# Deeper prefetch in the expert loop: a fourth gather buffer laid over the `blank` constant tile, a ninth list buffer, and lists and gathers issued one unit earlier

A Trainium2 kernel in raw Bass, reviewed for correctness before it was run.

## The reference

~~~python
import numpy as np
import jax
import jax.numpy as jnp
def _softmax(x, axis=-1):
    return jax.nn.softmax(x, axis=axis)
def _gelu(x):
    return jax.nn.gelu(x, approximate=True)
def _silu(x):
    return jax.nn.silu(x)
def _sigmoid(x):
    return jax.nn.sigmoid(x)
def _layernorm(x, axis=-1, eps=1e-05):
    m = jnp.mean(x, axis=axis, keepdims=True)
    v = jnp.var(x, axis=axis, keepdims=True)
    return (x - m) / jnp.sqrt(v + eps)
def _scatter_add(tgt, idx, src, axis=0):
    return tgt.at[idx].add(src)
def _segment_sum(src, seg, n):
    return jax.ops.segment_sum(src, seg, n)
kernel_name = 'mk_xattn_ffn_d1_seqx_r4_f8a158'
def setup_inputs(seed: int=0):
    np.random.seed(seed)
    _w = jnp.asarray
    def _rec_inputs():
        import jax
        import jax.numpy as jnp
        _rk = jax.random.key(seed)
        x = -0.000125 + 0.9999 * jax.random.normal(jax.random.fold_in(_rk, 1), (16, 112, 512), jnp.float32)
        _lenS = 112 - jax.random.randint(jax.random.fold_in(_rk, 7), (16,), 0, max(1, 112 // 4) + 1, jnp.int32)
        _lenS2 = 375 - jax.random.randint(jax.random.fold_in(_rk, 8), (16,), 0, max(1, 375 // 4) + 1, jnp.int32)
        _ctx_2048P = jax.random.normal(jax.random.fold_in(_rk, 11), (16, 16, 512), jnp.float32)
        _ctx_2048c = jax.random.dirichlet(jax.random.fold_in(_rk, 511), 0.3 * jnp.ones((16,), jnp.float32), (16, 375))
        _ctx_2048t = jnp.einsum('bsk,bkd->bsd', _ctx_2048c, _ctx_2048P)
        _ctx_2048t = _ctx_2048t * jax.lax.rsqrt(jnp.mean(jnp.square(_ctx_2048t)) + 1e-12) * 0.953939
        ctx_2048 = -0.000514642 + 1.00011 * (_ctx_2048t + 0.3 * jax.random.normal(jax.random.fold_in(_rk, 611), (16, 375, 512), jnp.float32))
        _validS = jnp.arange(112)[None, :] < _lenS[:, None]
        _validS2 = jnp.arange(375)[None, :] < _lenS2[:, None]
        _causal = jnp.tril(jnp.ones((112, 112), dtype=bool))
        mask_BxS2_bk0 = jnp.logical_not(jnp.broadcast_to(_validS2[:, :], (16, 375)))
        return (x, ctx_2048, mask_BxS2_bk0)
    x, ctx_2048, mask_BxS2_bk0 = _rec_inputs()
    def _L0_xattn_setup():
        import jax, jax.numpy as jnp
        import numpy as np
        key = jax.random.key(seed)
        k1, k2, k3 = jax.random.split(key, 3)
        B, S, D, M = (8, 512, 512, 128)
        hidden_states = jax.random.normal(k1, (B, S, D), dtype=jnp.float32)
        memory_tokens = jax.random.normal(k2, (B, M, D), dtype=jnp.float32)
        memory_mask = jax.random.randint(k3, (B, M), 0, 2).astype(jnp.bool_)
        return {'hidden_states': hidden_states, 'memory_tokens': memory_tokens, 'memory_mask': memory_mask}
    _L0_xattn_all = _L0_xattn_setup()
    _L0_xattn_in = {k: v for k, v in _L0_xattn_all.items() if k in ()}
    del _L0_xattn_all
    def _L0_ffn_setup():
        import jax, jax.numpy as jnp
        import numpy as np
        from jax import lax
        E = 64
        TOP_K = 8
        SEL_K = 4
        THRESH = 0.5
        H = 512
        F_INT = 192
        B, S = (1, 512)
        key = jax.random.key(seed)
        k0, k1, k2, k3, k4 = jax.random.split(key, 5)
        return {'hidden_states': jax.random.normal(k0, (B, S, H), jnp.float32), 'gate_weight': jax.random.normal(k1, (E, H), jnp.float32) * 0.02, 'gate_up_proj': jax.random.normal(k2, (E, 2 * F_INT, H), jnp.float32) * 0.02, 'down_proj': jax.random.normal(k3, (E, H, F_INT), jnp.float32) * 0.02, 'similarity': jax.random.uniform(k4, (E, E), jnp.float32)}
    _L0_ffn_all = _L0_ffn_setup()
    _L0_ffn_in = {k: v for k, v in _L0_ffn_all.items() if k in ('gate_weight', 'gate_up_proj', 'down_proj', 'similarity')}
    del _L0_ffn_all
    return {'x': x, 'ctx_2048': ctx_2048, 'mask_BxS2_bk0': mask_BxS2_bk0, 'L0_ffn_gate_weight': _L0_ffn_in['gate_weight'], 'L0_ffn_gate_up_proj': _L0_ffn_in['gate_up_proj'], 'L0_ffn_down_proj': _L0_ffn_in['down_proj'], 'L0_ffn_similarity': _L0_ffn_in['similarity']}
def reference(x, ctx_2048, mask_BxS2_bk0, L0_ffn_gate_weight, L0_ffn_gate_up_proj, L0_ffn_down_proj, L0_ffn_similarity):
    import jax
    import jax.numpy as jnp
    def _L0_xattn_ref(hidden_states, memory_tokens, memory_mask):
        import jax, jax.numpy as jnp
        import numpy as np
        B, S, D = hidden_states.shape
        scale = 1.0 / jnp.sqrt(jnp.asarray(D, hidden_states.dtype))
        scores = jnp.einsum('bsd,bmd->bsm', hidden_states, memory_tokens) * scale
        neg_inf = jnp.asarray(-1e+30, scores.dtype)
        scores = jnp.where(memory_mask[:, None, :], scores, neg_inf)
        attn = jax.nn.softmax(scores, axis=-1)
        readout = jnp.einsum('bsm,bmd->bsd', attn, memory_tokens)
        valid_b = jnp.any(memory_mask, axis=-1)
        out = jnp.where(valid_b[:, None, None], readout, jnp.zeros_like(readout))
        return out
    def _L0_ffn_ref(hidden_states, gate_weight, gate_up_proj, down_proj, similarity):
        import jax, jax.numpy as jnp
        import numpy as np
        from jax import lax
        E = 64
        TOP_K = 8
        SEL_K = 4
        THRESH = 0.5
        H = 512
        F_INT = 192
        B, S = (1, 512)
        b, s, h = hidden_states.shape
        x = hidden_states.reshape(-1, h)
        logits = x @ gate_weight.T
        probs = jax.nn.softmax(logits.astype(jnp.float32), axis=-1).astype(logits.dtype)
        top_val, top_idx = lax.top_k(probs, TOP_K)
        top_val = top_val / jnp.clip(top_val.sum(-1, keepdims=True), 1e-12)
        sim = similarity.astype(jnp.float32)
        diag = jnp.arange(E)
        sim = sim.at[diag, diag].set(1.0)
        primary_mask = jnp.zeros((E,), bool).at[top_idx[:, :SEL_K].reshape(-1)].set(True)
        secondary_mask = jnp.zeros((E,), bool).at[top_idx[:, SEL_K:].reshape(-1)].set(True)
        cand = jnp.where(primary_mask[None, :], sim, -jnp.inf)
        best_primary = jnp.argmax(cand, axis=-1)
        best_sim = jnp.max(cand, axis=-1)
        replace = secondary_mask & ~primary_mask & (best_sim >= THRESH)
        mapping = jnp.where(replace, best_primary, jnp.arange(E))
        rerouted = mapping[top_idx]
        rerouted = rerouted.at[:, :SEL_K].set(top_idx[:, :SEL_K])
        flat_e = rerouted.reshape(-1)
        order = jnp.argsort(flat_e)
        tok = order // TOP_K
        xs = x[tok]
        group_sizes = jnp.zeros((E,), jnp.int32).at[flat_e].add(1)
        gu = lax.ragged_dot(xs, jnp.swapaxes(gate_up_proj, 1, 2), group_sizes)
        gate, up = jnp.split(gu, 2, axis=-1)
        hact = jax.nn.silu(gate) * up
        y = lax.ragged_dot(hact, jnp.swapaxes(down_proj, 1, 2), group_sizes)
        w = top_val.reshape(-1)[order]
        out = jnp.zeros_like(x).at[tok].add(y * w[:, None])
        return out.reshape(b, s, h)
    x = x + _L0_xattn_ref(_layernorm(x, axis=-1), ctx_2048, mask_BxS2_bk0)
    x = x + _L0_ffn_ref(_layernorm(x, axis=-1), L0_ffn_gate_weight, L0_ffn_gate_up_proj, L0_ffn_down_proj, L0_ffn_similarity)
    return x
_drawn_inputs = setup_inputs
def setup_inputs(seed=0):
    import zlib
    import numpy as np
    out = dict(_drawn_inputs(seed))
    spreads = {}
    factors = {'L0_ffn_gate_weight': 6.136, 'L0_ffn_gate_up_proj': 5.499, 'L0_ffn_down_proj': 5.502}
    for name, (base, spread) in spreads.items():
        noise = np.random.default_rng([zlib.crc32(name.encode()), seed]).standard_normal(out[name].shape)
        drawn = base * np.exp(spread * noise) if base else spread * noise
        out[name] = jnp.asarray(drawn.astype(out[name].dtype))
    for name, factor in factors.items():
        out[name] = (out[name] * factor).astype(out[name].dtype)
    return out
~~~

## The kernel before

This version passed the check below.

Parts that the change does not touch are left out, as marked.

~~~python
from contextlib import ExitStack
import concourse.bass as bass
from concourse import mybir
ALU = mybir.AluOpType
ACT = mybir.ActivationFunctionType
AX = mybir.AxisListType.X
F32 = mybir.dt.float32
F32R = mybir.dt.float32r
BF16 = mybir.dt.bfloat16
I32 = mybir.dt.int32
U32 = mybir.dt.uint32
U8 = mybir.dt.uint8
P = 128
B, T, D = 16, 112, 512
M, MK = 375, 3
MC = 128
MP = MK * MC
DK = D // P
E, TOPK, SELK = 64, 8, 4
THRESH = 0.5
F = 192
FR = F - P
TOK = B * T
LIST_PARTS = (2048, 16)
LIST = sum(LIST_PARTS)
FILLED = 1920
GROUPS = 5
LINE = 16
BLANKS = 128
PADS = 512
OVER = 128
PAD_LIST = E * LIST
ENTERS = T * TOPK // P
NSENT = TOPK - SELK
MAX_OVER = 128
OVER_STEPS = TOK // OVER
SIZES = [(2, 3, 128), (8, 3, 112), (7, 3, 96), (17, 2, 128), (16, 2, 112), (12, 2, 96), (1, 2, 80)]
RANKED = [(nt, m) for n, nt, m in SIZES for _ in range(n)]
STATIC = len(RANKED)
CAP_STEPS = []
_first = 0
for _i, (_n, _nt, _m) in enumerate(SIZES):
    _first += _n
    _next = SIZES[_i + 1][1] * SIZES[_i + 1][2] if _i + 1 < len(SIZES) else 0
    CAP_STEPS.append((_first, _nt * _m - _next))
TILES_BEFORE = [sum(nt for nt, m in RANKED[:u]) for u in range(STATIC + 1)]
SUM_TILES = [sum(nt for nt, m in RANKED[i::2]) for i in range(2)]
WIDE = max(nt * m for nt, m in RANKED)
RAW1, LISTS, XGS = 3, 8, 3
W1_PARTS = 3
W1_PART = DK * 2 * F // W1_PARTS
XS, CTXS, STORED = 6, 3, 3
assert STATIC == E - 1
EPS = 1e-5
SCALE = float(D) ** -0.5
NEG = 1e30
LOW_KEY = -87.33
class At:
    def __init__(self, n):
        self.n = n
        self.par, self.turn = n % 2, n // 2
        self.four, self.turn4 = n % 4, n // 4
    def on(self, ring):
        return self.n % ring
    def nth(self, ring):
        return self.n // ring
    def __sub__(self, lag):
        return At(self.n - lag)
class Unit:
    def __init__(self, n, g=None):
        self.loop = g is not None
        self.slot = n
        self.nt, self.m = RANKED[n] if n < STATIC else (1, OVER)
        self.rows = self.nt * self.m
        self.n = n if g is None else g + n
        self.t0 = TILES_BEFORE[n] if g is None else g + TILES_BEFORE[n]
        self.tile = TILES_BEFORE[n]
    def on(self, ring):
        return self.slot % ring
    def turn(self, ring):
        return self.n // ring if not self.loop else self.n - self.slot + self.slot // ring
    def turn_of_tile(self, ring, t):
        earlier = sum(1 for v in range(self.slot) if v % ring == self.slot % ring and RANKED[v][0] > t)
        return earlier if not self.loop else self.n - self.slot + earlier
    def sums(self):
# ... lines 86 to 97 left out
def program(nc, x, ctx, ctxT, mask, gwT, w1, w2a, w2b, sim, out):
    table = nc.dram_tensor("list_table", (PAD_LIST + BLANKS, LINE), I32, kind="Internal").ap()
    second = nc.dram_tensor("second_sum", (TOK, D), F32, kind="Internal").ap()
    normed = nc.dram_tensor("normed_tokens", (TOK, D), F32, kind="Internal").ap()
    with ExitStack() as stack:
        def sb(name, shape, dt=F32):
            return stack.enter_context(nc.sbuf_tensor(name, shape, dt))
# ... lines 105 to 107 left out
        def sb1(name, shape, dt=F32):
            return early.enter_context(nc.sbuf_tensor(name, shape, dt))
        def two1(name, shape, dt=F32):
            return [sb1(f"{name}{i}", shape, dt) for i in range(2)]
        def rstd_tiles(name):
            return {k: early.enter_context(nc.sbuf_tensor(f"rstd_{name}_{k}", [T, 1], F32)) for k in ("var", "log", "rough", "square", "half", "exact")}
        def sem(name):
            return stack.enter_context(nc.semaphore(name))
# ... lines 116 to 119 left out
        bank = [stack.enter_context(nc.psum_tensor(f"bank{i}", [P, 512], F32)) for i in range(8)]
# ... lines 121 to 130 left out
        spread_to = sb("spread_to", [T, P])
        turn_of = sb("turn_of", [T, P - T, ENTERS])
        column_is = sb("column_is", [T, ENTERS])
        cap_is = sb("cap_is", [E, len(SIZES)])
        cap = sb("cap", [E, 1])
        over_thr = sb("over_thr", [E, OVER_STEPS])
        over_row = sb("over_row", [1, MAX_OVER])
        row_i = sb("row_i", [P, 1], I32)
        row = sb("row", [P, 1])
        zeros = sb("zeros", [P, D])
        blank = sb("blank", [P, BLANKS, LINE], I32)
        sim_s = sb("sim_s", [E, E])
        gw_s = sb("gw_s", [P, DK, E])
        x1 = [sb(f"x1_{i}", [T, D]) for i in range(STORED)]
        xn2 = [sb(f"xn2_{i}", [T, D]) for i in range(STORED)]
        slot8 = [sb(f"slot8_{i}", [P, ENTERS], I32) for i in range(4)]
        token = [sb(f"token_{i}", [P, ENTERS, LINE], I32) for i in range(4)]
        prim = sb("prim", [E, E]); pen = sb("pen", [E, E]); simd = sb("simd", [E, E])
        sime = sb("sime", [E, E]); cand = sb("cand", [E, E]); candm = sb("candm", [E, E])
        best = sb("best", [E, 8]); bidx = sb("bidx", [E, 8], U32); bidxf = sb("bidxf", [E, 1])
        cp = sb("cp", [E, 1]); tot = sb("tot", [E, 1]); sec = sb("sec", [E, 1])
        rep = sb("rep", [E, 1]); repl = sb("repl", [E, 1]); diff = sb("diff", [E, 1])
        ahead = sb("ahead", [E, E]); own_key = sb("own_key", [E, 1]); all_keys = sb("all_keys", [E, E])
        rank = sb("rank", [E, 1]); perm = sb("perm", [E, E])
        of_expert = sb("of_expert", [E, 4]); of_rank = sb("of_rank", [E, 4])
        over_is = sb("over_is", [E, OVER_STEPS]); nover = sb("nover", [E, 1]); nover_b = sb("nover_b", [E, 16], BF16)
        cum = sb("cum", [E, 1]); before_ = sb("before_", [E, 1]); begun = sb("begun", [E, MAX_OVER])
        owns = sb("owns", [E, MAX_OVER]); entry = sb("entry", [E, 1]); first = sb("first", [E, 1])
        over_at = sb("over_at", [1, MAX_OVER])
        prow = sb("prow", [1, 2 * E + 2 * MAX_OVER + 1], I32)
        raw1 = [sb(f"raw1_{i}", [P, DK * 2 * F]) for i in range(RAW1)]
        raw2 = two("raw2_", [P, 2, D])
        w1h = [sb("w1h0", [P, DK, 2 * F], F32R)]
        w1l = [sb("w1l0", [P, DK, 2 * F], F32R)]
        w2h = [sb("w2h0", [P, 2, D], F32R)]
        w2l = [sb("w2l0", [P, D], F32R)]
        xg = [sb(f"xg{i}", [P, 3, D]) for i in range(XGS)]
        lists = [sb(f"list{i}", [P, 3, LINE], I32) for i in range(LISTS)]
        over_list = sb("over_list", [P, 1], I32); over_wt = sb("over_wt", [P, 1])
        xa = [sb1(f"x_in{i}", [T, D]) for i in range(XS)]
        ctxT_s = [sb1(f"ctxT_s{i}", [P, DK, MP]) for i in range(CTXS)]
        ctx_s = [sb1(f"ctx_s{i}", [MC, MK, D]) for i in range(CTXS)]
        mask_s = sb1("mask_s", [B, M], U8); masked = sb1("masked", [B, M], BF16); of_batch = sb1("of_batch", [B, B, T], BF16)
        st_a = sb1("st_a", [T, 6]); mv_a = sb1("mv_a", [T, 2]); rstd_a = rstd_tiles("a")
        xn = two1("xn", [T, D])
        xnT = two1("xnT", [P, DK, T])
        shift_a = sb1("shift_a", [T, 1]); shift_c = sb1("shift_c", [T, 1])
        nmax = two1("nmax", [T, 1])
        pr = two1("probs", [T, MP])
        rsum = two1("rsum", [T, 1])
        pT = two1("probsT", [MC, MK, T])
        rinv = sb1("rinv", [T, 1]); rval = sb1("rval", [T, 1])
        st_c = sb1("st_c", [T, 6]); mv_c = sb1("mv_c", [T, 2]); rstd_c = rstd_tiles("c")
        xn2T = two1("xn2T", [P, DK, T])
        lmax = sb1("lmax", [T, 1])
        key = two1("key", [T, E + NSENT])
        key8 = sb1("key8", [T, NSENT + TOPK])
        rest = sb1("rest", [T, 2, E + NSENT])
        mk = two1("mk", [T, 2, E], BF16)
        run = two1("run", [T, 2, E], BF16)
        eall = two1("eall", [T, E])
        esum = two1("esum", [T, 1])
        s8 = sb1("s8", [T, 1]); s8c = sb1("s8c", [T, 1]); s8i = sb1("s8i", [T, 1])
        placed = sb1("placed", [T, E]); of_entry = sb1("of_entry", [T, TOPK, E]); w8 = sb1("w8", [T, TOPK])
        entry8 = sb1("entry8", [T, 2, TOPK]); last8 = sb1("last8", [T, 2, ENTERS])
        early.close()
        w2h.append(sb("w2h1", [P, 2, D], F32R))
        w2l.append(sb("w2l1", [P, D], F32R))
        w1h.append(sb("w1h1", [P, DK, 2 * F], F32R))
        w1l.append(sb("w1l1", [P, DK, 2 * F], F32R))
        xh = two("xh", [P, DK, WIDE], F32R)
        xl = two("xl", [P, DK, WIDE], F32R)
        sg = sb("sg", [P, 2, WIDE])
# ... lines 204 to 206 left out
        ys = two("ys", [P, 3, D])
        const_pool = sem("const_pool"); const_dve = sem("const_dve"); const_in = sem("const_in")
        filled = sems("filled", GROUPS)
        x_in = sems("x_in", XS); ctxT_in = sems("ctxT_in", CTXS); ctx_in = sems("ctx_in", CTXS)
# ... lines 211 to 219 left out
        plan_ps = sem("plan_ps"); c_plan = sem("c_plan")
        w1_in = [sem(f"w1_in{i}") for i in range(RAW1)]; w2_in = sem2("w2_in")
        list_in = [sem(f"list_in{i}") for i in range(LISTS)]
        gathered = [[sem(f"gathered{i}_{t}") for t in range(3)] for i in range(XGS)]; scattered = sem2("scattered"); cleared_sum = sem("cleared_sum"); merged = sem("merged"); kept = sem("kept")
        w1h_s = sem("w1h_s"); w1l_s = sem("w1l_s"); w2h_s = sem("w2h_s"); w2l_s = sem("w2l_s")
        xT_ps = sem("xT_ps"); gu_ps = sem("gu_ps"); y_ps = sem("y_ps")
# ... lines 226 to 228 left out
        NORM, NORMED, SCORE, RESID, RENORM, TOP, PLACE, SLOTS = 1, 1, 1, 2, 1, 2, 1, 1
# ... lines 230 to 261 left out
        def taking_turns(slot, *stages):
            going = []
            batches(slot, *((lag, lambda b, stage=stage: going.append(stage(b))) for lag, stage in stages))
            while going:
                going = [chain for chain in going if next(chain, "ended") != "ended"]
# ... lines 267 to 274 left out
        LAST = Unit(STATIC)
# ... lines 276 to 281 left out
        def stage(do, n, *args):
            if 0 <= n < STATIC:
                do(Unit(n), *args)
        def early_stage(do, n, *args):
            if 0 <= n <= STATIC:
                do(Unit(n), *args)
        def overs_of(eng):
            eng.wait_ge(c_plan, PLAN)
            return eng.value_load(prow[0:1, NOVERS:NOVERS + 1], min_val=1, max_val=MAX_OVER - 1)
        def over_loop(eng, late, early):
            overs = overs_of(eng)
            with eng.Fori(0, overs) as g:
                late(Unit(STATIC, g))
                early(Unit(STATIC, g + 1))
            return overs
        block = stack.enter_context(nc.Block())
        @block.sync
        def _(sp):
            CLEAR_AT = [B - 1, B, B + 1]
# ... lines 301 to 315 left out
            def fill_lists(i):
                done = filled[i // (FILLED // BLANKS // GROUPS)]
                quarter = P // (PADS // BLANKS)
                source = blank[i % (PADS // BLANKS) * quarter:(i % (PADS // BLANKS) + 1) * quarter].rearrange("p n c -> p (n c)")
                per_expert = table[0:PAD_LIST].rearrange("(e n) c -> e (n c)", e=E)
                for e in range(0, E, quarter):
                    sp.dma_start(per_expert[e:e + quarter, i * BLANKS * LINE:(i + 1) * BLANKS * LINE], source).then_inc(done, 16)
            def clear_sum(i):
                sp.dma_start(second[i * P:(i + 1) * P, :], zeros[:, 0:D]).then_inc(cleared_sum, 16)
            def slot(s):
# ... lines 326 to 332 left out
                if s.n == 0:
                    sp.wait_ge(const_pool, 2 + PADS // BLANKS)
                    sp.dma_start(table[PAD_LIST:PAD_LIST + BLANKS].rearrange("(o n) c -> o (n c)", o=1),
                                 blank[0:1].rearrange("o n c -> o (n c)")).then_inc(filled[0], 16)
                if 0 <= s.n < FILLED // BLANKS:
                    fill_lists(s.n)
                batches(s, (2, store), (3, store_normed))
# ... lines 340 to 342 left out
            def weights_of(u):
                at = bass.ds(u.n - STATIC + 2 * E + MAX_OVER, 1) if u.loop else (
                    slice(E + u.n, E + u.n + 1) if u.n < STATIC else slice(2 * E + MAX_OVER, 2 * E + MAX_OVER + 1))
                return sp.value_load(prow[0:1, at], min_val=0, max_val=E - 1)
            def load_list(u):
                if u.loop:
                    split_wait(sp, kept, (u.n - STATIC) * KEPT)
                    split_wait(sp, gathered[u.on(XGS)][0], u.turn_of_tile(XGS, 0) * 16)
                else:
                    wait(sp, scattered[u.sums()], u.landed(LISTS))
                if u.slot < STATIC:
                    at = sp.value_load(prow[0:1, u.n:u.n + 1], min_val=0, max_val=E - 1) * LIST
                else:
                    i = bass.ds(u.n - STATIC + 2 * E, 1) if u.loop else slice(2 * E, 2 * E + 1)
                    at = sp.value_load(prow[0:1, i], min_val=0, max_val=PAD_LIST)
                rows = table[bass.ds(at, u.rows), :].rearrange("(t p) c -> p t c", p=u.m)
                sp.dma_start(lists[u.on(LISTS)][0:u.m, 0:u.nt, :], rows).then_inc(list_in[u.on(LISTS)], 16)
            def load_w1(u):
                split_wait(sp, w1l_s, u.units_freed(RAW1))
                e = weights_of(u)
                for i in range(W1_PARTS):
                    part = slice(i * W1_PART, (i + 1) * W1_PART)
                    sp.dma_start(raw1[u.on(RAW1)][:, part], w1[bass.ds(e, 1), :, part].rearrange("a p f -> (a p) f")
                                 ).then_inc(w1_in[u.on(RAW1)], 16)
            def load_w2(u):
                split_wait(sp, w2l_s, u.units_freed(2))
                e = weights_of(u)
                sp.dma_start(raw2[u.on(2)][:, 0, :], w2a[bass.ds(e, 1)].rearrange("a p f -> (a p) f")).then_inc(w2_in[u.on(2)], 16)
                sp.dma_start(raw2[u.on(2)][0:FR, 1, :], w2b[bass.ds(e, 1)].rearrange("a p f -> (a p) f")).then_inc(w2_in[u.on(2)], 16)
            load_w1(Unit(0))
            load_w1(Unit(1))
            load_w2(Unit(0))
            load_w1(Unit(2))
            load_w2(Unit(1))
            for i in range(4):
                sp.wait_ge(tabled[i], B // 4 * ENTERS * 16)
            for n in range(4):
                load_list(Unit(n))
            for r in range(STATIC):
                if r + 4 == STATIC:
                    sp.wait_ge(c_plan, PLAN)
                early_stage(load_list, r + 4)
                if r > 0:
                    early_stage(load_w1, r + 2)
                early_stage(load_w2, r + 1) if r > 0 else None
            def next_over(u):
                load_list(u)
                load_w1(u)
                load_w2(u)
            overs = over_loop(sp, lambda u: None, next_over)
            sp.wait_ge(scattered[0], SUM_TILES[0] * 16)
            split_wait(sp, scattered[1], (overs + SUM_TILES[1]) * 16)
            sp.wait_ge(merged, 16)
            split_wait(sp, list_in[LAST.on(LISTS)], (overs + LAST.turn(LISTS) + 1) * 16)
            split_wait(sp, w1_in[LAST.on(RAW1)], (overs + LAST.turn(RAW1) + 1) * 16 * W1_PARTS)
            split_wait(sp, w2_in[LAST.on(2)], (overs + LAST.turn(2) + 1) * 32)
            split_wait(sp, gathered[LAST.on(XGS)][0], (overs + LAST.turn_of_tile(XGS, 0) + 1) * 16)
        @block.gpsimd
        def _(pool):
            nc.gpsimd.memset(ident[:], 0.0).then_inc(cleared, 1)
            pool.wait_ge(cleared, 1)
            nc.gpsimd.affine_select(out=ident[:], in_=ident[:], compare_op=ALU.not_equal, fill=1.0, base=0,
                                    pattern=[[-1, P]], channel_multiplier=1).then_inc(const_pool, 1)
            nc.gpsimd.memset(zeros[:], 0.0).then_inc(const_pool, 1)
            nc.gpsimd.memset(blank[:], 0).then_inc(cleared, 1)
            for i in range(4):
                nc.gpsimd.memset(token[i][:], 0).then_inc(cleared, 1)
            pool.wait_ge(cleared, 6)
            quarter = P // (PADS // BLANKS)
            for i in range(PADS // BLANKS):
                nc.gpsimd.iota(blank[i * quarter:(i + 1) * quarter, :, 0], [[1, BLANKS]], base=TOK + i * BLANKS,
                               channel_multiplier=0).then_inc(const_pool, 1)
            pool.wait_ge(const_pool, 2 + PADS // BLANKS)
            nc.gpsimd.memset(tri[:], -1.0).then_inc(cleared, 1)
            nc.gpsimd.memset(tri_incl[:], 1.0).then_inc(cleared, 1)
            nc.gpsimd.memset(spread_to[:], 1.0).then_inc(cleared, 1)
            nc.gpsimd.memset(turn_of[:], 0.0).then_inc(cleared, 1)
            pool.wait_ge(cleared, 10)
            nc.gpsimd.affine_select(out=tri[:], in_=tri[:], compare_op=ALU.is_gt, fill=0.0, base=0,
                                    pattern=[[1, T]], channel_multiplier=-1).then_inc(const_pool, 1)
            nc.gpsimd.affine_select(out=tri_incl[:], in_=tri_incl[:], compare_op=ALU.is_ge, fill=0.0, base=0,
                                    pattern=[[1, E]], channel_multiplier=-1).then_inc(const_pool, 1)
            nc.gpsimd.memset(ones_b[:], 1.0).then_inc(const_pool, 1)
            nc.gpsimd.memset(minus[:], -1.0).then_inc(const_pool, 1)
            nc.gpsimd.memset(ones_f[:], 1.0).then_inc(const_pool, 1)
            nc.gpsimd.iota(col_i[:], [[1, MAX_OVER]], base=0, channel_multiplier=0).then_inc(const_pool, 1)
            nc.gpsimd.iota(row_i[:], [[0, 1]], base=0, channel_multiplier=1).then_inc(const_pool, 1)
            nc.gpsimd.affine_select(out=spread_to[:], in_=spread_to[:], compare_op=ALU.is_ge, fill=0.0, base=T * ENTERS,
                                    pattern=[[-ENTERS, P]], channel_multiplier=1).then_inc(cleared, 1)
            nc.gpsimd.affine_select(out=turn_of[:], in_=turn_of[:], compare_op=ALU.not_equal, fill=1.0, base=0,
                                    pattern=[[-ENTERS, P - T], [-1, ENTERS]], channel_multiplier=1).then_inc(const_pool, 1)
            for i in range(4):
                nc.gpsimd.iota(token[i][:, :, 0], [[1, ENTERS]], base=T * (i - 4) - T * ENTERS,
                               channel_multiplier=ENTERS).then_inc(cleared, 1)
            pool.wait_ge(cleared, 15)
            nc.gpsimd.affine_select(out=spread_to[:], in_=spread_to[:], compare_op=ALU.is_ge, fill=0.0,
                                    base=-T * ENTERS + ENTERS - 1, pattern=[[ENTERS, P]], channel_multiplier=-1
                                    ).then_inc(const_pool, 1)
            for i in range(4):
                nc.gpsimd.iota(token[i][0:T, :, 0], [[0, ENTERS]], base=T * (i - 4), channel_multiplier=1).then_inc(const_pool, 1)
            for p in range(2):
                for i in range(NSENT):
                    nc.gpsimd.memset(key[p][:, E + i:E + i + 1], float(i + 1)).then_inc(const_pool, 1)
            for p in range(2):
                nc.gpsimd.memset(pr[p][:, M:MP], 0.0).then_inc(const_pool, 1)
            for i in range(NSENT):
                nc.gpsimd.memset(key8[:, i:i + 1], float(i + 1)).then_inc(const_pool, 1)
            nc.gpsimd.memset(of_expert[:], 0.0).then_inc(const_pool, 1)
            for i in range(XGS):
                nc.gpsimd.memset(xg[i][:], 0.0).then_inc(const_pool, 1)
            nc.gpsimd.memset(run[0][:], 0.0).then_inc(const_pool, 1)
            def enter(b):
                for i in range(GROUPS):
                    if b.n == i * (FILLED // GROUPS) // T:
                        pool.wait_ge(filled[i], ((FILLED // BLANKS // GROUPS) * 2 + (i == 0)) * 16)
                split_wait(pool, c_slots, (b.n + 1) * SLOTS)
                for k in range(ENTERS):
                    pool.indirect_dma_start(table, bass.IndirectOffsetOnAxis(ap=slot8[b.four][:, k:k + 1], axis=0),
                                            token[b.four][:, k, :], None).then_inc(tabled[b.four], 16)
            phase1(pool, lambda s: batches(s, (4, enter)))
            for i in range(STORED):
                stores = len(range(i, B, STORED))
                pool.wait_ge(xn2_out[i], stores * 16)
                pool.wait_ge(x1_out[i], stores * 16)
            pool.wait_ge(cleared_sum, TOK // P * 16)
            pool.wait_ge(c_plan, PLAN_STATIC)
            def gather(u):
                split_wait(pool, list_in[u.on(LISTS)], (u.turn(LISTS) + 1) * 16)
                split_wait(pool, xT_ps, u.tiles_freed(XGS))
                for t in range(u.nt):
                    pool.indirect_dma_start(xg[u.on(XGS)][0:u.m, t, :], None, normed,
                                            bass.IndirectOffsetOnAxis(ap=lists[u.on(LISTS)][0:u.m, t, 0:1], axis=0),
                                            bounds_check=TOK - 1, oob_is_err=False).then_inc(gathered[u.on(XGS)][t], 16)
            def scatter(u):
                split_wait(pool, scattered[u.sums()], u.landed_before())
                for t in range(u.nt):
                    split_wait(pool, ys_s, u.t0 + t + 1)
                    pool.indirect_dma_start((out, second)[u.sums()], bass.IndirectOffsetOnAxis(ap=lists[u.on(LISTS)][0:u.m, t, 0:1], axis=0),
                                            ys[u.on(2)][0:u.m, t, :], None, compute_op=ALU.add, bounds_check=TOK - 1, oob_is_err=False
                                            ).then_inc(scattered[u.sums()], 16)
            pool.wait_ge(const_pool, CONSTS)
            gather(Unit(0))
            gather(Unit(1))
            for r in range(STATIC + 2):
                early_stage(gather, r + 2)
                stage(scatter, r - 2)
            def keep_list(u):
                split_wait(pool, scattered[u.sums()], u.landed_before())
                nc.gpsimd.tensor_copy(over_list[:], lists[u.on(LISTS)][:, 0, 0:1]).then_inc(kept, 1)
                nc.gpsimd.tensor_copy(over_wt[:], lists[u.on(LISTS)][:, 0, 1:2].bitcast(F32)).then_inc(kept, 1)
            def scatter_over(u):
                split_wait(pool, kept, (u.n - STATIC + 1) * KEPT)
                split_wait(pool, ys_s, u.t0 + 1)
                pool.indirect_dma_start(second, bass.IndirectOffsetOnAxis(ap=over_list[:], axis=0),
                                        ys[u.on(2)][0:u.m, 0, :], None, compute_op=ALU.add, bounds_check=TOK - 1, oob_is_err=False
                                        ).then_inc(scattered[u.sums()], 16)
            overs = overs_of(pool)
            with pool.Fori(0, overs) as g:
                keep_list(Unit(STATIC, g))
                gather(Unit(STATIC, g + 1))
                scatter_over(Unit(STATIC, g))
            pool.wait_ge(scattered[0], SUM_TILES[0] * 16)
            split_wait(pool, scattered[1], (overs + SUM_TILES[1]) * 16)
            pool.dma_start(out[0:TOK, :], second[0:TOK, :], accum_op=ALU.add, max_dma_last_dim=8192).then_inc(merged, 16)
        @block.vector
        def _(dve):
            v = nc.vector
            def norm(b):
                ch = Chain(dve, c_norm, NORM, b.n)
                dve.wait_ge(x_in[b.on(XS)], (b.nth(XS) + 1) * 16)
                wait(dve, xn_s, b.n)
                yield from ch.link(v.bn_stats(st_a[:], xa[b.on(XS)][:]))
                yield from ch.link(v.bn_aggr(mv_a[:], st_a[:]))
                yield from ch.link(v.tensor_scalar(rstd_a["var"][:], mv_a[:, 1:2], EPS, None, ALU.add), tell=True)
                ch.done()
            def newton(ch, r):
                yield from ch.link(v.tensor_tensor(r["square"][:], r["rough"][:], r["rough"][:], ALU.mult))
                yield from ch.link(v.tensor_scalar(r["half"][:], r["square"][:], r["var"][:], -0.5, ALU.mult, ALU.mult))
                yield from ch.link(v.scalar_tensor_tensor(r["exact"][:], r["half"][:], 1.5, r["rough"][:], ALU.add, ALU.mult))
            def normed_x(b):
                ch = Chain(dve, c_normed, NORMED, b.n)
# ... lines 524 to 557 left out
            def top(b):
# ... lines 559 to 563 left out
                yield from ch.link(v.tensor_scalar(k[:, 0:E], bank[5][0:T, 0:E], lmax[:], LOW_KEY, ALU.subtract, ALU.max), tell=True, alone=True)
                yield from ch.link(v.max(key8[:, NSENT:], k[:, 0:E]))
                yield from ch.link(v.match_replace(rest[:, 1, 0:E], key8[:, NSENT:], k[:, 0:E], 5.0))
                yield from ch.link(v.match_replace(rest[:, 0, :], key8[:, 0:TOPK], k[:], 5.0))
                wait(dve, place_ps, b.n - 1)
# ... lines 569 to 600 left out
            def constants():
                dve.wait_ge(const_pool, CONSTS)
                dve.wait_ge(const_in, 32)
                v.tensor_copy(col[:], col_i[:]).then_inc(const_dve, 1)
# ... lines 605 to 673 left out
            def slot(s):
# ... lines 675 to 684 left out
                taking_turns(s, (4, publish))
            dve.wait_ge(const_pool, 1)
            v.tensor_copy(of_batch[:], ident[0:B, 0:B].unsqueeze(2).to_broadcast([B, B, T])).then_inc(of_batch_s, 1)
            phase1(dve, slot)
# ... lines 689 to 696 left out
            def h_gate(u):
                W = u.rows
# ... lines 699 to 703 left out
            def h_rest(u):
                W = u.rows
# ... lines 706 to 709 left out
            def h_low(u):
                W = u.rows
# ... lines 712 to 724 left out
            def w1_low(u):
                dve.wait_ge(w1h_s, u.n + 1)
                wait(dve, gu_ps, u.units_freed(2) * 3)
                v.tensor_tensor(w1l[u.on(2)][:].rearrange("p c f -> p (c f)"), raw1[u.on(RAW1)][:],
                                w1h[u.on(2)][:].rearrange("p c f -> p (c f)").bitcast(F32), ALU.subtract).then_inc(w1l_s, 1)
            def w2_low(u):
# ... lines 731 to 734 left out
                v.tensor_tensor(w2h[b][FR:P, 1, :], raw2[b][0:FR, 1, :], w2h[b][0:FR, 1, :].bitcast(F32),
                                ALU.subtract).then_inc(w2l_s, 1)
            w1_low(Unit(0))
            x_low(Unit(0), (0, 1, 2))
            for r in range(STATIC):
                early_stage(x_low, r + 1, (0, 1))
                early_stage(w1_low, r + 1)
                stage(h_gate, r)
                early_stage(x_low, r + 1, (2,))
                stage(h_rest, r)
                stage(h_low, r)
# ... lines 746 to 756 left out
        def _(act):
# ... lines 758 to 803 left out
            def silu_gate(u):
                W = u.rows
# ... lines 806 to 808 left out
            def silu_rest(u):
                W = u.rows
                act.wait_ge(gu_ps, u.n * 3 + 3)
                a.activation(sg[0:FR, 1, 0:W], bank[2][0:FR, 0:W], ACT.Silu).then_inc(silu_s, 1)
            def h_high(u):
                W = u.rows
# ... lines 815 to 817 left out
            def y_out(u):
                if u.loop:
                    split_wait(act, kept, (u.n - STATIC + 1) * KEPT)
                wait(act, scattered[u.sums()], u.landed_before() if u.loop else u.landed(2))
                for t in range(u.nt):
                    act.wait_ge(y_ps, u.t0 + t + 1)
                    of_row = over_wt[:] if u.loop else lists[u.on(LISTS)][0:u.m, t, 1:2].bitcast(F32)
                    a.activation(ys[u.on(2)][0:u.m, t, :], y_bank(u, t)[0:u.m, :], ACT.Copy, scale=of_row).then_inc(ys_s, 1)
            def x_high(u, ts):
# ... lines 827 to 831 left out
            def w1_high(u):
                act.wait_ge(w1_in[u.on(RAW1)], (u.turn(RAW1) + 1) * 16 * W1_PARTS)
                wait(act, gu_ps, u.units_freed(2) * 3)
                a.copy(w1h[u.on(2)][:].rearrange("p c f -> p (c f)"), raw1[u.on(RAW1)][:]).then_inc(w1h_s, 1)
            def w2_high(u):
                act.wait_ge(w2_in[u.on(2)], (u.turn(2) + 1) * 32)
# ... lines 838 to 840 left out
                a.copy(w2h[b][0:FR, 1, :], raw2[b][0:FR, 1, :]).then_inc(w2h_s, 1)
            w1_high(Unit(0))
            x_high(Unit(0), (0, 1, 2))
            for r in range(STATIC):
                early_stage(x_high, r + 1, (0, 1))
                early_stage(w1_high, r + 1)
                stage(silu_gate, r)
                early_stage(x_high, r + 1, (2,))
                stage(silu_rest, r)
                stage(h_high, r)
                stage(y_out, r - 1)
                stage(w2_high, r)
            y_out(Unit(STATIC - 1))
            def late(u):
                silu_gate(u)
# ... lines 856 to 864 left out
        def _(pe):
            pe.wait_ge(const_pool, 1)
            def turn_probs(b):
                pe.wait_ge(probs_sb, b.n + 1)
# ... lines 869 to 930 left out
            def slot(s):
                if s.n == 1:
                    pe.wait_ge(const_pool, CONSTS)
                if s.n == 2:
                    pe.wait_ge(const_in, 32)
# ... lines 936 to 953 left out
            def turn_rows(u, ts):
                for t in ts:
                    if t < u.nt:
                        pe.wait_ge(gathered[u.on(XGS)][t], (u.turn_of_tile(XGS, t) + 1) * 16)
                        wait(pe, xl_s, freed_before(u, t, 2))
                        for c in range(DK):
                            mm = pe.transpose(turned(u, t)[:, c, :], xg[u.on(XGS)][0:u.m, t, c * P:(c + 1) * P],
                                              ident[0:u.m, 0:u.m])
                        mm.then_inc(xT_ps, 1)
            def gate_up(u, m):
                W = u.rows
# ... lines 965 to 972 left out
                    wait(pe, h_s, u.n * 3)
                for c in range(DK):
                    wh, wl = w1h[b][:, c, m * P:(m + 1) * P], w1l[b][:, c, m * P:(m + 1) * P]
                    mh, ml = xh[b][:, c, 0:W], xl[b][:, c, 0:W]
                    pe.matmul(bank[m][:, 0:W], wh, mh, start=(c == 0), stop=False)
                    pe.matmul(bank[m][:, 0:W], wh, ml, start=False, stop=False)
                    mm = pe.matmul(bank[m][:, 0:W], wl, mh, start=False, stop=(c == DK - 1))
                mm.then_inc(gu_ps, 1)
            def down(u):
                b = u.on(2)
                pe.wait_ge(hl_s, u.n + 1)
                pe.wait_ge(w2l_s, u.n + 1)
                for t in range(u.nt):
                    wait(pe, ys_s, freed_before(u, t, 3))
                    s = slice(t * u.m, (t + 1) * u.m)
                    o = y_bank(u, t)[0:u.m, :]
                    pe.matmul(o, hh[b][:, 0, s], w2h[b][:, 0, :], start=True, stop=False)
                    pe.matmul(o, hh[b][:, 0, s], w2l[b][:], start=False, stop=False)
                    pe.matmul(o, hl[b][:, 0, s], w2h[b][:, 0, :], start=False, stop=False)
                    pe.matmul(o, hh[b][:, 1, s], w2h[b][:, 1, :], start=False, stop=False)
                    pe.matmul(o, hl[b][:, 1, s], w2h[b][:, 1, :], start=False, stop=True).then_inc(y_ps, 1)
            turn_rows(Unit(0), (0, 1, 2))
            for r in range(STATIC):
                early_stage(turn_rows, r + 1, (0, 1))
                stage(gate_up, r, 0)
                early_stage(turn_rows, r + 1, (2,))
                stage(gate_up, r, 1)
                stage(gate_up, r, 2)
                stage(down, r - 1)
            down(Unit(STATIC - 1))
            def late(u):
                for m in range(3):
                    gate_up(u, m)
                down(u)
            over_loop(pe, late, lambda u: turn_rows(u, (0,)))
DVE_CONSTS = 13 + len(CAP_STEPS)
CONSTS = 19 + PADS // BLANKS + XGS + 3 * NSENT
NOVERS = 2 * E + 2 * MAX_OVER
KEPT = 2
PLAN_STATIC, PLAN = 2, 5
TOTALS_AT = B + 2
def kernel(x, ctx_2048, mask_BxS2_bk0, L0_ffn_gate_weight, L0_ffn_gate_up_proj, L0_ffn_down_proj, L0_ffn_similarity):
    import numpy as np
    import concourse.bacc as bacc
    from concourse.bass_utils import run_bass_kernel_spmd
    ctx = np.pad(np.asarray(ctx_2048), ((0, 0), (0, MP - M), (0, 0)))
    ctxT = ctx.transpose(0, 2, 1).reshape(B, DK, P, MP).transpose(0, 2, 1, 3)
    ctx = ctx.reshape(B, MK, MC, D).transpose(0, 2, 1, 3)
    gwT = np.asarray(L0_ffn_gate_weight).T.reshape(DK, P, E).transpose(1, 0, 2)
    gu = np.asarray(L0_ffn_gate_up_proj)
    gate, up = gu[:, :F], gu[:, F:]
    w1 = np.concatenate([gate[:, :P], up[:, :P], gate[:, P:], up[:, P:]], axis=1)
    w1 = w1.transpose(0, 2, 1).reshape(E, DK, P, 2 * F).transpose(0, 2, 1, 3).reshape(E, P, DK * 2 * F)
    w2 = np.asarray(L0_ffn_down_proj).transpose(0, 2, 1)
    data = {
        "in_x": np.asarray(x), "in_ctx": ctx, "in_ctxT": ctxT,
        "in_mask": np.asarray(mask_BxS2_bk0), "in_gwT": gwT, "in_w1": w1,
        "in_w2a": w2[:, :P], "in_w2b": w2[:, P:], "in_sim": np.asarray(L0_ffn_similarity),
    }
    data = {k: np.ascontiguousarray(a) for k, a in data.items()}
    nc = bacc.Bacc("TRN2", target_bir_lowering=False, num_devices=1)
    args = [nc.dram_tensor(k, a.shape, mybir.dt.from_np(a.dtype), kind="ExternalInput").ap() for k, a in data.items()]
    args.append(nc.dram_tensor("out_rows", (TOK, D), F32, kind="ExternalOutput").ap())
    program(nc, *args)
    rows = run_bass_kernel_spmd(nc, [data], core_ids=[0]).results[0]["out_rows"]
    return rows[:TOK].reshape(B, T, D)
~~~

## The change

The change lets token gathers run three units ahead of the expert matmuls instead of two, so that more of the indirect-DMA latency is hidden. The fourth gather buffer costs no new SBUF: it is an fp32 view of `blank`, whose only work is to fill the list table during the attention phase. The list ring grows from 8 to 9 and lists are loaded five units ahead, so each gather still finds its list ready. The new buffer is zeroed by Pool after the fills have finished, and the constant counts are adjusted to match.

~~~diff
--- before.py
+++ after.py
@@ -45,9 +45,9 @@
     CAP_STEPS.append((_first, _nt * _m - _next))
 TILES_BEFORE = [sum(nt for nt, m in RANKED[:u]) for u in range(STATIC + 1)]
 SUM_TILES = [sum(nt for nt, m in RANKED[i::2]) for i in range(2)]
 WIDE = max(nt * m for nt, m in RANKED)
-RAW1, LISTS, XGS = 3, 8, 3
+RAW1, LISTS, XGS = 3, 9, 4
 W1_PARTS = 3
 W1_PART = DK * 2 * F // W1_PARTS
 XS, CTXS, STORED = 6, 3, 3
 assert STATIC == E - 1
@@ -163,9 +163,10 @@
         w1h = [sb("w1h0", [P, DK, 2 * F], F32R)]
         w1l = [sb("w1l0", [P, DK, 2 * F], F32R)]
         w2h = [sb("w2h0", [P, 2, D], F32R)]
         w2l = [sb("w2l0", [P, D], F32R)]
-        xg = [sb(f"xg{i}", [P, 3, D]) for i in range(XGS)]
+        xg = [sb(f"xg{i}", [P, 3, D]) for i in range(XGS - 1)]
+        xg.append(blank[:].rearrange("p n c -> p (n c)")[:, 0:3 * D].bitcast(F32).rearrange("p (t d) -> p t d", t=3))
         lists = [sb(f"list{i}", [P, 3, LINE], I32) for i in range(LISTS)]
         over_list = sb("over_list", [P, 1], I32); over_wt = sb("over_wt", [P, 1])
         xa = [sb1(f"x_in{i}", [T, D]) for i in range(XS)]
         ctxT_s = [sb1(f"ctxT_s{i}", [P, DK, MP]) for i in range(CTXS)]
@@ -375,14 +376,14 @@
             load_w1(Unit(2))
             load_w2(Unit(1))
             for i in range(4):
                 sp.wait_ge(tabled[i], B // 4 * ENTERS * 16)
-            for n in range(4):
+            for n in range(5):
                 load_list(Unit(n))
             for r in range(STATIC):
-                if r + 4 == STATIC:
+                if r + 5 == STATIC:
                     sp.wait_ge(c_plan, PLAN)
-                early_stage(load_list, r + 4)
+                early_stage(load_list, r + 5)
                 if r > 0:
                     early_stage(load_w1, r + 2)
                 early_stage(load_w2, r + 1) if r > 0 else None
             def next_over(u):
@@ -447,9 +448,9 @@
                 nc.gpsimd.memset(pr[p][:, M:MP], 0.0).then_inc(const_pool, 1)
             for i in range(NSENT):
                 nc.gpsimd.memset(key8[:, i:i + 1], float(i + 1)).then_inc(const_pool, 1)
             nc.gpsimd.memset(of_expert[:], 0.0).then_inc(const_pool, 1)
-            for i in range(XGS):
+            for i in range(XGS - 1):
                 nc.gpsimd.memset(xg[i][:], 0.0).then_inc(const_pool, 1)
             nc.gpsimd.memset(run[0][:], 0.0).then_inc(const_pool, 1)
             def enter(b):
                 for i in range(GROUPS):
@@ -479,13 +480,14 @@
                     split_wait(pool, ys_s, u.t0 + t + 1)
                     pool.indirect_dma_start((out, second)[u.sums()], bass.IndirectOffsetOnAxis(ap=lists[u.on(LISTS)][0:u.m, t, 0:1], axis=0),
                                             ys[u.on(2)][0:u.m, t, :], None, compute_op=ALU.add, bounds_check=TOK - 1, oob_is_err=False
                                             ).then_inc(scattered[u.sums()], 16)
-            pool.wait_ge(const_pool, CONSTS)
-            gather(Unit(0))
-            gather(Unit(1))
+            nc.gpsimd.memset(xg[XGS - 1], 0.0).then_inc(const_pool, 1)
+            pool.wait_ge(const_pool, CONSTS + 1)
+            for n in range(XGS - 1):
+                gather(Unit(n))
             for r in range(STATIC + 2):
-                early_stage(gather, r + 2)
+                early_stage(gather, r + XGS - 1)
                 stage(scatter, r - 2)
             def keep_list(u):
                 split_wait(pool, scattered[u.sums()], u.landed_before())
                 nc.gpsimd.tensor_copy(over_list[:], lists[u.on(LISTS)][:, 0, 0:1]).then_inc(kept, 1)
@@ -1005,9 +1007,9 @@
                     gate_up(u, m)
                 down(u)
             over_loop(pe, late, lambda u: turn_rows(u, (0,)))
 DVE_CONSTS = 13 + len(CAP_STEPS)
-CONSTS = 19 + PADS // BLANKS + XGS + 3 * NSENT
+CONSTS = 19 + PADS // BLANKS + XGS - 1 + 3 * NSENT
 NOVERS = 2 * E + 2 * MAX_OVER
 KEPT = 2
 PLAN_STATIC, PLAN = 2, 5
 TOTALS_AT = B + 2
~~~

## The check

The check is the build for the chip, then a run in the instruction-level simulator with its race detector on. The run must end, and the outputs must be finite and agree with the reference within bounds. The ways it can end:

A. it passes
B. a data race: two accesses to the same memory (SBUF, PSUM or DRAM) that nothing orders, a PSUM bank conflict among them
C. a semaphore race: a wait that different increments can meet, or an increment or clear that is not ordered with a wait and can change what the wait sees
D. deadlock or hang: instructions wait on each other for ever, whether the build finds the cycle, the simulator stops, or the run times out
E. NaN or inf turns up in an output or on the way
F. wrong values: finite, but they differ from the reference by more than the check allows
G. a read of memory that was never written or still holds another tile's data, or an access out of bounds
H. the build refuses the kernel: no space, an operand or instruction that the hardware rules do not allow, or a check of the builder such as low-precision accumulation
I. the chip stops the program with an error

## The review, before the run

**Reuse of `blank` as `xg[3]`.** The view needs 3·512 words and `blank` has 128·16 = 2048 words per partition.
- The visible readers are SP's fill DMAs. Pool's `enter` waits for group i at b = 0, 3, 6, 10 and 13, all below B = 16.
- Each wait is for 3·2·16 = 96, plus 16 in group 0 for the pad DMA. This equals the increments issued.
- The new memset follows those waits in Pool's program, so it is ordered after them.
- `pool.wait_ge(const_pool, CONSTS + 1)` orders the memset before the first gather. Rows skipped by the bounds check in a buffer's first gather therefore hold zeros.

**`const_pool`.** CONSTS is 19+4+3+12 = 38, as before. The extra increment comes later, from the same engine, and the other waits shown on it use `wait_ge`. Safe.

**Gather ring of 4.**
- Units 0 to 2 are gathered before the loop, and `gather(r + 3)` then covers 3 to 63.
- Reuse waits on `xT_ps` through `tiles_freed(XGS)`, one global count in PE order, so ring parity does not matter.
- Unit 63 uses `xg[3]` at turn 15 (earlier users 3, 7, …, 59). `turn_of_tile` gives the same number.
- `gather(r+3)` needs unit r-1 transposed, which PE does earlier, so no cycle appears.

**Plan wait.** `r + 5 == STATIC` still stands just before `load_list(63)`. Safe.

**Overflow loop.** Unit 63 uses list 0 at turn 7. The `kept` and `gathered` waits still cover each reuse, and the final waits are computed from `LAST`.

**Space and views.** One more list costs 192 bytes per partition. Early and late tensors shift together, so their overlay is unchanged. The same-width bitcast already appears on the lists.

**List ring of 9: least trust.** `load_list` overwrites `lists[n % 9]`, last used by unit n-9. Its static guard is `wait(sp, scattered[u.sums()], u.landed(LISTS))`.
- `scattered` holds two semaphores, split by unit parity: `SUM_TILES` uses `RANKED[i::2]`, and scatters alternate between `out` and `second`.
- With ring 8, units n and n-8 share a parity, so the wait covers the scatter that read the slot. With ring 9, units n and n-9 have opposite parities.
- Loading list 9 into slot 0 must follow scatter(0), which counts on `scattered[0]`. The code waits on `scattered[1]`.
- If `landed(9)` counts same-parity units up to n-9, it is zero for n = 9. For n = 10 it covers unit 0, while slot 1 was read by unit 1.
- The body of `landed` is not shown, but no threshold on that semaphore names the completion of unit n-9.

**Could another chain order it?**
- Before `load_list(n)`, SP has waited in `load_w1(n-4)` and `load_w2(n-5)`. These reach DVE's low parts of unit n-7.
- ACT's `w2_high(n-7)` follows `y_out(n-8)`, which waits only for scatter n-10. So ACT's scale read of list n-9 is ordered, but the scatter is not.
- `y_out(n-7)` is the first to wait for scatter n-9, and it comes after `w2_high(n-7)` on ACT.
- PE and DVE imply `gather(n-6)`, which Pool issues at r = n-9. `scatter(n-9)` is issued at r = n-7.
- SP's previous `load_list(n-1)` uses the right semaphore but reaches only n-11.

So SP's DMA write of `lists[n % 9]` and the index read of `scatter(n-9)` are unordered, first for n = 9. In time the scatter probably finishes first, so wrong values are less likely than a report from the race detector. A pass would need `landed` to over-wait by a unit, or a detector that does not follow the index operand.

Chances: A 18%, B 69%, C 3%, D 3%, E 0.5%, F 2%, G 1.5%, H 2.5%, I 0.5%.

Forecast: B

## The result

The version failed with a semaphore race.

~~~text
SemaphoreRace: SP (I-1637) waits for semaphore $187 scattered1 >= 432, which can be met by Pool (I-5230) (incremented it to 400), Pool (I-5234) (incremented it to 416), Pool (I-5264) (incremented it to 432) and also by Pool (I-5230) (incremented it to 400), Pool (I-5234) (incremented it to 416), Pool (I-5268) (incremented it to 448): on hardware the wait may pass after either.
~~~

## The repair

A later version passed the same check. Against the failing version:

~~~diff
--- before.py
+++ after.py
@@ -40,19 +40,19 @@
 CAP_STEPS = []
 _first = 0
 for _i, (_n, _nt, _m) in enumerate(SIZES):
     _first += _n
     _next = SIZES[_i + 1][1] * SIZES[_i + 1][2] if _i + 1 < len(SIZES) else 0
     CAP_STEPS.append((_first, _nt * _m - _next))
 TILES_BEFORE = [sum(nt for nt, m in RANKED[:u]) for u in range(STATIC + 1)]
 SUM_TILES = [sum(nt for nt, m in RANKED[i::2]) for i in range(2)]
 WIDE = max(nt * m for nt, m in RANKED)
-RAW1, LISTS, XGS = 3, 9, 4
+RAW1, LISTS, XGS = 3, 10, 4
 W1_PARTS = 3
 W1_PART = DK * 2 * F // W1_PARTS
 XS, CTXS, STORED = 6, 3, 3
 assert STATIC == E - 1
 EPS = 1e-5
 SCALE = float(D) ** -0.5
 NEG = 1e30
 LOW_KEY = -87.33
 class At:
~~~

## Why

The fault is `LISTS` = 9 combined with the reuse guard in `load_list`, `wait(sp, scattered[u.sums()], u.landed(LISTS))`. `scattered` is two semaphores, one for even units and one for odd, as `RANKED[i::2]` in `SUM_TILES` shows. Slot `n % 9` was last used by unit n-9, which has the other parity. The guard therefore looks at a semaphore that does not count that unit.

The number in the message shows how. `SIZES` gives units 0 to 16 three tiles and units 17 to 62 two. Each tile is one indirect DMA that adds 16.

- `scattered[1]`: units 1 to 15 bring it to 24 tiles (384), unit 17 to 416, unit 19 to 448. No odd unit ends at 432.
- `scattered[0]`: units 0 to 16 bring it to 27 tiles, which is 432.

So 432 is the count at which unit 16 has landed on `scattered[0]`, but SP waits for it on `scattered[1]`. Since 16 = 25 - 9, the wait belongs to `load_list(25)`, which refills slot 7. The body of `landed` is left out. The value fits a sum over units of unit n-ring's parity up to n-ring.

On `scattered[1]`, 432 falls inside unit 19. I-5230 and I-5234 take the count to 400 and 416, so they are unit 17's two tiles. I-5264 (432) and I-5268 (448) are unit 19's. `scatter` issues those two in a loop with no wait between them for the first to land. Either may finish first and carry 416 to 432, and those are the two alternatives the tool prints.

On the same reading, earlier trips escape because both parities have only three-tile units. For odd n from 9 to 23 the threshold ends exactly at unit n-8. For even n from 10 to 24 it ends at unit n-10. From n = 25 the two sums differ by one tile. For example n = 26 waits for 416 on `scattered[0]`, inside unit 16 (400, 416, 432).

The repair changes only `LISTS`, from 9 to 10. Units n and n-10 share a parity, so count and semaphore belong together again. For n = 25 the threshold becomes the sum of the odd units 1 to 15, which is 384 on `scattered[1]` and the end of a unit. This is a cure and not a silencing, because the wait now directly names the completion of the scatter that last read the slot. It costs one more list buffer.

The fourth gather buffer over `blank`, its memset, the constant counts, the five-list lookahead and the three-unit gather lead all remain in the passing version and have nothing to do with the fault. Keeping nine lists and waiting on the semaphore of unit n-9 would also match count and semaphore; not run.

The message does not say whether list bytes were ever overwritten too early. On the reading above, the misdirected waits still trail Pool's issue of `scatter(n-9)`, directly or through the previous `load_list`. The message names only the semaphore race.

## On a chip

The ambiguity is real on a chip: the Trainium skill's page "DMA: Bandwidth & Descriptors" says a DMA's 16 engines finish independently and two DMAs in flight on one semaphore can fill a count together. Damage from the reported wait is not shown. Either way Pool has already issued at least one of unit 19's scatters, which come after `scatter(16)` in its program, so list 7 was probably free.

## The review in hindsight

The review named the cause and chose another letter. It saw that "with ring 9, units n and n-9 have opposite parities" and that the code waits on the wrong semaphore, then forecast a data race and gave C 3%.

The step that outran the evidence is "So SP's DMA write of `lists[n % 9]` and the index read of `scatter(n-9)` are unordered"; the run did not report that race. The review looked for order in the weight chain, and judged the misdirected wait under one reading of `landed`, which counts same-parity units up to n-9; the body is left out, so that choice is no fault in itself.

The other reading, a sum over unit n-9's own parity, was not put into numbers. `SIZES` was enough for that: even units reach 27 tiles at unit 16, while odd units go 24, 26, 28. A threshold of 27 tiles on the odd semaphore lies between the two unordered DMAs of one unit, which is a semaphore race by construction.

## What to carry to other kernels

When a ring changes size, check that the new size still keeps a buffer's successive users on the same semaphore; a guard that picks from a parity-split pair by the new user's index needs an even ring, or must pick by the old user's index. Then check each threshold against the running count of the semaphore actually waited on. If it falls between increments of DMAs issued without waiting for one another to land, the wait has no single meaning, even when it usually passes late enough. Equal tile counts can hide this for many trips, so count past the place where the sizes change.
